# A change to a kernel

A Trainium2 kernel in raw Bass. Each change is traced through the code before it is run; then its result is given, and at the end why.

## The inputs

From the reference program:

~~~python
kernel_name = 'mk_prb_d2_jaxref_r8_0aa1d8'
~~~

The reference program's inputs, by name, type and shape:

~~~text
L0_attn_hidden_states: float32 [4, 1024, 256]
L0_attn_attention_mask: int32 [2, 512]
L0_attn_ln_g: float32 [256]
L0_attn_ln_b: float32 [256]
L0_attn_Wq: float32 [256, 256]
L0_attn_bq: float32 [256]
L0_attn_Wqa: float32 [256, 256]
L0_attn_bqa: float32 [256]
L0_attn_Wk: float32 [256, 256]
L0_attn_bk: float32 [256]
L0_attn_Wka: float32 [256, 256]
L0_attn_bka: float32 [256]
L0_attn_Wv: float32 [256, 256]
L0_attn_bv: float32 [256]
L0_ffn_lut: float32 [16]
L0_ffn_gate_idx: int32 [688, 256]
L0_ffn_up_idx: int32 [688, 256]
L0_ffn_down_idx: int32 [256, 688]
L1_attn_w_qkv: float32 [768, 256]
L1_attn_b_qkv: float32 [768]
L1_attn_w_o: float32 [256, 256]
L1_attn_b_o: float32 [256]
L1_ffn_gate_weight: float32 [8, 256]
L1_ffn_gate_w: float32 [8, 176, 256]
L1_ffn_up_w: float32 [8, 176, 256]
L1_ffn_down_w: float32 [8, 256, 176]
L1_ffn_sh_gate_w: float32 [352, 256]
L1_ffn_sh_up_w: float32 [352, 256]
L1_ffn_sh_down_w: float32 [256, 352]
~~~

## The kernel

This version passes the check below. Parts that the changes do not touch are left out, as marked.

~~~python
from contextlib import ExitStack
import concourse.bass as bass
from concourse import mybir
F32 = mybir.dt.float32
F32R = mybir.dt.float32r
BF16 = mybir.dt.bfloat16
I32 = mybir.dt.int32
ALU = mybir.AluOpType
ACT = mybir.ActivationFunctionType
AX = mybir.AxisListType
P = 128
B, S, D = 4, 1024, 256
# ... lines 13 to 16 left out
NT = B * S // P
# ... lines 18 to 27 left out
H, HD = 16, D // 16
# ... lines 29 to 33 left out
PART = 3
VW = 32
LANE = 32
def wait(eng, sem, value):
    if not isinstance(value, int) or value > 0:
        eng.wait_ge(sem, value)
# ... lines 40 to 65 left out
def build(nc, a, out, stop_after=None):
    with ExitStack() as whole:
        def persistent(name, shape, dt, ctx=whole):
            return ctx.enter_context(nc.sbuf_tensor(name, shape, dt))
        def sem(name):
            return whole.enter_context(nc.semaphore(name))
# ... lines 72 to 78 left out
        pair = persistent("stat_work", [P, 4, NT], F32)
# ... lines 80 to 91 left out
        if stop_after in (0, 1):
            block = whole.enter_context(nc.Block())
            @block.sync
            def _(sp):
                sp.dma_start(out.rearrange("b (n p) d -> p (b n) d", p=P), x_sb[:]).then_inc(stored, 16)
                sp.wait_ge(stored, 16)
def prepare_and_run_layer0(nc, a, scope, sem, x_sb, ident, mean, var, rstd, shift, stat_raw, eps_col, x_loaded):
    def sb(name, shape, dt, ctx=scope):
        return ctx.enter_context(nc.sbuf_tensor(name, shape, dt))
# ... lines 101 to 113 left out
    with ExitStack() as ctx:
# ... lines 115 to 140 left out
        def _(sp):
# ... lines 142 to 150 left out
        def _(act):
# ... lines 152 to 170 left out
        def _(pool):
# ... lines 172 to 177 left out
        def _(dve):
# ... lines 179 to 226 left out
        def _(pe):
            pe.wait_ge(w_loaded, 5 * 16)
            pe.wait_ge(small_loaded, 8 * 16)
            for i in (WQ, WK, WV):
                for c in range(KD):
                    for k in range(KD):
                        ins = pe.matmul(pb_bias[:, i * KD + c:i * KD + c + 1], w_raw[:, i, k, c * P:(c + 1) * P],
# ... lines 234 to 249 left out
def run_layer0(nc, scope, sem, x_sb, ident, rstd, shift, rstd_h, shift_h, ones, bias, w_hi, w_lo, f_hi, f_lo,
               gate_up, down):
    def sb(name, shape, dt=F32):
        return scope.enter_context(nc.sbuf_tensor(name, shape, dt))
# ... lines 254 to 260 left out
    ps = scope.enter_context(nc.psum_tensor("ps0", [P, 8, 512], F32))
# ... lines 262 to 280 left out
    def _(pe):
        def transposes(m, first=False):
            for t in range(2 * KD):
# ... lines 284 to 287 left out
                for j in range(TT):
                    ins = pe.transpose(ring[:, t, j * P:(j + 1) * P], tok[:, j, k * P:(k + 1) * P], ident[:])
                ins.then_inc(xt_ps, 1)
        def projection(i, first, hi, lo):
            for c in range(KD):
                for k in range(KD):
                    o = slice(c * P, (c + 1) * P)
                    ins = split3(pe, proj[:, c, :], w_hi[:, i, k, o], w_lo[:, i, k, o], hi[:, first + k, :],
                                 lo[:, first + k, :], k == 0, k == KD - 1)
                ins.then_inc(proj_ps, 1)
        def gate_and_up(n, c):
# ... lines 299 to 302 left out
            for w in range(2):
                for k in range(KD):
                    ins = split3(pe, ring[0:F0C[c], r + w, :], gate_up(f_hi, w, k, c), gate_up(f_lo, w, k, c),
                                 xt_hi[:, k, :], xt_lo[:, k, :], k == 0, k == KD - 1)
                ins.then_inc(gu_ps, 1)
        def down_chunk(n, c):
# ... lines 309 to 312 left out
            for j in range(TT):
# ... lines 314 to 319 left out
                ins = pe.matmul(acc[:, j, :], hid_hi[f, c % 2, t], down(f_lo, c), start=False, stop=False,
# ... lines 321 to 323 left out
        def body(n, u, last):
            wait(pe, xt_hi_ok, n * 4 + 4)
            wait(pe, xt_lo_ok, n * 4 + 4)
            wait(pe, attn_ok, n * KD)
            projection(WQ, KD, xt_hi, xt_lo)
            gate_and_up(n, 0)
            gate_and_up(n, 1)
            wait(pe, chi_ok, n * 2 * KD + KD)
            wait(pe, clo_ok, n * 2 * KD + KD)
            projection(WQA, 0, c_hi, c_lo)
            gate_and_up(n, 2)
            wait(pe, exp_ok, n * 2 * KD + KD)
            projection(WK, KD, xt_hi, xt_lo)
            down_chunk(n, 0)
            gate_and_up(n, 3)
            down_chunk(n, 1)
            gate_and_up(n, 4)
            down_chunk(n, 2)
            wait(pe, chi_ok, n * 2 * KD + 2 * KD)
            wait(pe, clo_ok, n * 2 * KD + 2 * KD)
            projection(WKA, 0, c_hi, c_lo)
            gate_and_up(n, 5)
            down_chunk(n, 3)
            wait(pe, exp_ok, n * 2 * KD + 2 * KD)
            projection(WV, KD, xt_hi, xt_lo)
            if not last:
                transposes(n + 1)
            down_chunk(n, 4)
            down_chunk(n, 5)
            wait(pe, attn_ok, n * KD + KD)
            for j in range(TT):
                for k in range(KD):
                    ins = pe.matmul(acc[:, j, k * P:(k + 1) * P], mixed[:, k, j * P:(j + 1) * P], ident[:],
                                    start=False, stop=(k == KD - 1 and j % 2 == 1), skip_group_check=True)
                if j % 2:
                    ins.then_inc(acc_ps, 1)
        steps(pe, body)
    @block.scalar
    def _(act):
# ... lines 363 to 378 left out
        def hidden_high(n, c):
# ... lines 380 to 383 left out
            act.activation(hid_hi[f, c % 2, :], hid[f, c % 2, :], ACT.Copy).then_inc(hid_hi_ok, 1)
        def exponentials(n, which, i):
            for c in range(KD):
                wait(act, proj_ps, n * 5 * KD + (3 * KD if which else KD) + c + 1)
                act.activation(e_sb[:, c, :], proj[:, c, :], ACT.Exp, scale=SCALE0,
                               bias=bias[:, i, c:c + 1]).then_inc(exp_ok, 1)
        twice_normalised(0)
        transposed(0)
        def body(n, u, last):
            for c in range(KD):
                wait(act, proj_ps, n * 5 * KD + c + 1)
                act.activation(q_sb[:, c, :], proj[:, c, :], ACT.Identity, bias=bias[:, WQ, c:c + 1]).then_inc(q_ok, 1)
            if not last:
                twice_normalised(n + 1)
            silu_of(n, 0)
            silu_of(n, 1)
            hidden_high(n, 0)
            hidden_high(n, 1)
            exponentials(n, 0, WQA)
            silu_of(n, 2)
            hidden_high(n, 2)
            silu_of(n, 3)
            silu_of(n, 4)
            hidden_high(n, 3)
            for c in range(KD):
                wait(act, mixed_ok, n * KD + c + 1)
                act.activation(c_hi[:, c, :], mixed[:, c, :], ACT.Copy).then_inc(chi_ok, 1)
            hidden_high(n, 4)
            exponentials(n, 1, WKA)
            silu_of(n, 5)
            hidden_high(n, 5)
            if not last:
                transposed(n + 1)
        steps(act, body)
    @block.gpsimd
    def _(pool):
        def hidden_low(n, c):
            wait(pool, hid_hi_ok, n * C0 + c + 1)
            f = slice(0, F0C[c])
            pool.tensor_tensor(hid_lo[f, c % 2, :], hid[f, c % 2, :], hid_hi[f, c % 2, :],
                               ALU.subtract).then_inc(hid_lo_ok, 1)
        def body(n, u, last):
            hidden_low(n, 0)
            hidden_low(n, 1)
            for c in range(KD):
                wait(pool, exp_ok, n * 2 * KD + c + 1)
                pool.tensor_tensor(q_sb[:, c, :], q_sb[:, c, :], e_sb[:, c, :], ALU.mult).then_inc(times_ok, 1)
            hidden_low(n, 2)
            hidden_low(n, 3)
            hidden_low(n, 4)
            for c in range(KD):
                wait(pool, exp_ok, n * 2 * KD + KD + c + 1)
                pool.tensor_tensor(q_sb[:, c, :], mixed[:, c, :], e_sb[:, c, :], ALU.mult).then_inc(times_ok, 1)
            hidden_low(n, 5)
        steps(pool, body)
    @block.vector
    def _(dve):
# ... lines 441 to 446 left out
        def transposed_low(m):
            for t in range(2 * KD):
                wait(dve, xt_hi_ok, m * 4 + t + 1)
                dve.tensor_tensor(xt_lo[:, t, :], ring[:, t, :], xt_hi[:, t, :], ALU.subtract).then_inc(xt_lo_ok, 1)
# ... lines 451 to 477 left out
        def body(n, u, last):
# ... lines 479 to 481 left out
            for c in range(KD):
                wait(dve, chi_ok, n * 2 * KD + c + 1)
                dve.tensor_tensor(c_lo[:, c, :], q_sb[:, c, :], c_hi[:, c, :], ALU.subtract).then_inc(clo_ok, 1)
# ... lines 485 to 500 left out
            for c in range(KD):
                wait(dve, chi_ok, n * 2 * KD + KD + c + 1)
                dve.tensor_tensor(c_lo[:, c, :], mixed[:, c, :], c_hi[:, c, :], ALU.subtract).then_inc(clo_ok, 1)
# ... lines 504 to 541 left out
def load_layer1(nc, a, ctx, sem, x_sb, mean, var, rstd, shift, stat_raw, eps_col, gu_hi, gu_lo, dn_hi, dn_lo, qkv_hi,
# ... lines 543 to 550 left out
        sem(n) for n in names.split())
# ... lines 552 to 557 left out
    def _(sp):
        sp.dma_start(qkv[:], a["w_qkv"].rearrange("(k p) o -> p k o", p=P)).then_inc(qkv_loaded, 16)
        sp.dma_start(rt[:], a["router"].rearrange("(k p) o -> p k o", p=P)).then_inc(qkv_loaded, 16)
        for w, (routed_w, shared_w) in enumerate((("gate_w", "sh_gate"), ("up_w", "sh_up"))):
            for k in range(KD):
# ... lines 563 to 565 left out
                sp.dma_start(gu[:, w, k, shared], a[shared_w][rows, :]).then_inc(gu_loaded, 16)
    @block.scalar
    def _(act):
# ... lines 569 to 579 left out
        act.activation(qkv_hi[:], qkv[:], ACT.Copy).then_inc(hi_ok, 1)
        act.activation(rt_hi[:], rt[:], ACT.Copy).then_inc(hi_ok, 1)
        wait(act, gu_loaded, 8 * 16)
        for w in range(2):
            for k in range(KD):
                act.activation(gu_hi[:, w, k, :], gu[:, w, k, :], ACT.Copy).then_inc(hi_ok, 1)
        wait(act, dn_loaded, (1 + C1 - CX) * 16)
        for h in range(2):
            c = slice(h * C1 // 2, (h + 1) * C1 // 2)
            act.activation(dn_hi[:, c, :], dn[:, c, :], ACT.Copy).then_inc(hi_ok, 1)
# ... lines 590 to 593 left out
    def _(pool):
# ... lines 595 to 612 left out
        pool.tensor_tensor(gu_lo[:, 1, 1, :], gu[:, 1, 1, :], gu_hi[:, 1, 1, :], ALU.subtract).then_inc(lo_pool, 1)
        wait(pool, hi_ok, 8)
        c = slice(C1 // 2, C1)
        pool.tensor_tensor(dn_lo[:, c, :], dn[:, c, :], dn_hi[:, c, :], ALU.subtract).then_inc(lo_pool, 1)
        wait(pool, lo_pool, 2)
    @block.vector
    def _(dve):
        stats_of(dve)
        wait(dve, hi_ok, 1)
        dve.tensor_tensor(qkv_lo[:], qkv[:], qkv_hi[:], ALU.subtract).then_inc(lo_dve, 1)
        wait(dve, hi_ok, 2)
        dve.tensor_tensor(rt_lo[:], rt[:], rt_hi[:], ALU.subtract).then_inc(lo_dve, 1)
        for i, (w, k) in enumerate(((0, 0), (0, 1), (1, 0))):
            wait(dve, hi_ok, 3 + i)
            dve.tensor_tensor(gu_lo[:, w, k, :], gu[:, w, k, :], gu_hi[:, w, k, :], ALU.subtract).then_inc(lo_dve, 1)
        wait(dve, hi_ok, 7)
        c = slice(0, C1 // 2)
        dve.tensor_tensor(dn_lo[:, c, :], dn[:, c, :], dn_hi[:, c, :], ALU.subtract).then_inc(lo_dve, 1)
# ... lines 631 to 637 left out
def layer1_steps(nc, scope, sem, x_sb, ident, rstd, shift, scratch, gu_hi, gu_lo, dn_hi, dn_lo, qkv_hi, qkv_lo,
                 rt_hi, rt_lo, expert_of, before8, before4, w_parts, bv_row, bo_row, qk_bias):
    def sb(name, shape, dt=F32):
        return scope.enter_context(nc.sbuf_tensor(name, shape, dt, side="right"))
# ... lines 642 to 655 left out
    ps = scope.enter_context(nc.psum_tensor("ps1", [P, 8, 512], F32))
# ... lines 657 to 663 left out
    (xtok, xt_ps, xt_hi_ok, xt_lo_ok, logits_ok, route, exp_ok, w_ready, turned_ps, w_turned_ok, qk_ps, part1, rest_ok, part2,
     part3, v_ps, v_ok, gu_ps, silu_ok, prod_ok, spread_ps, weighted_ok, hid_hi_ok, hid_lo_ok, down_ok,
     x2_ok, out_ok, ones_ok, ident_bf_ok) = (sem(n) for n in names)
# ... lines 667 to 684 left out
    def _(pe):
        def transposes(m, k):
# ... lines 687 to 692 left out
            for j in range(TT):
                ins = pe.transpose(misc[:, j * P:(j + 1) * P], x_tok[:, j, k * P:(k + 1) * P], ident[:])
            ins.then_inc(xt_ps, 1)
        def router(m, par):
            wait(pe, xt_hi_ok, m * KD + KD)
            wait(pe, xt_lo_ok, m * KD + KD)
            for j in range(TT):
                t = slice(j * P, (j + 1) * P)
                for k in range(KD):
# ... lines 702 to 705 left out
                    ins = pe.matmul(logits[:, j, :], xt_hi[:, par, k, t], rt_lo[:, k, :], start=False,
                                    stop=(k == KD - 1), skip_group_check=True)
            ins.then_inc(logits_ok, 1)
        def gate_and_up(n, par, i):
# ... lines 710 to 718 left out
            for w in range(2):
                for k in range(KD):
                    ins = split3(pe, ring[0:F1C[c], r + w, :], gu_hi[:, w, k, f], gu_lo[:, w, k, f],
                                 xt_hi[:, par, k, :], xt_lo[:, par, k, :], k == 0, k == KD - 1)
                ins.then_inc(gu_ps, 1)
# ... lines 724 to 728 left out
        def down_chunk(n, i):
# ... lines 730 to 735 left out
            for j in range(TT):
# ... lines 737 to 741 left out
                ins = pe.matmul(acc[:, j, :], hid_hi[f, i % 2, t], dn_lo[f, c, :], start=False, stop=(i == C1 - 1),
                                skip_group_check=True)
            ins.then_inc(down_ok, 1)
# ... lines 745 to 748 left out
        def body(n, par, last):
            wait(pe, silu_ok, n * C1)
            wait(pe, prod_ok, n * C1)
            for c in range(NQK):
                o = slice(c * P, (c + 1) * P)
                for k in range(KD):
                    ins = split3(pe, ring[:, c, :], qkv_hi[:, k, o], qkv_lo[:, k, o], xt_hi[:, par, k, :],
                                 xt_lo[:, par, k, :], k == 0, k == KD - 1)
                ins.then_inc(qk_ps, 1)
            for h in range(2):
                wait(pe, rest_ok, n * NQK + h + 1)
                o = slice(2 * D, 3 * D)
                for jj in range(2):
                    j = 2 * h + jj
                    t, dst = slice(j * P, (j + 1) * P), ring[:, h, jj * D:(jj + 1) * D]
                    for k in range(KD):
                        pe.matmul(dst, xt_hi[:, par, k, t], qkv_hi[:, k, o], start=(jj == 0 and k == 0), stop=False,
                                  skip_group_check=True)
                        pe.matmul(dst, xt_lo[:, par, k, t], qkv_hi[:, k, o], start=False, stop=False,
                                  skip_group_check=True)
                        ins = pe.matmul(dst, xt_hi[:, par, k, t], qkv_lo[:, k, o], start=False, stop=(k == KD - 1),
                                        skip_group_check=True)
                ins.then_inc(v_ps, 1)
            for i in range(C1):
                gate_and_up(n, par, i)
                if i == C1 - CX:
                    wait(pe, w_ready, n + 1)
                    for j in range(TT):
                        ins = pe.transpose(turned[:, j * P:(j + 1) * P], w_parts[:, j, :], ident_bf[:])
                    ins.then_inc(turned_ps, 1)
                if i >= 2:
                    down_chunk(n, i - 2)
                if ORDER1[i] < CX:
                    spread_weights(n, ORDER1[i])
                if i in TURN_AT and not last:
                    transposes(n + 1, TURN_AT.index(i))
            down_chunk(n, C1 - 2)
            if not last:
                router(n + 1, 1 - par)
            down_chunk(n, C1 - 1)
        steps(pe, body)
    @block.scalar
    def _(act):
        def transposed(m, par, k):
            wait(act, xt_ps, m * KD + k + 1)
            act.activation(xt_hi[:, par, k, :], misc, ACT.Copy).then_inc(xt_hi_ok, 1)
# ... lines 795 to 798 left out
        def second_part(n, c):
            wait(act, rest_ok, n * NQK + c + 1)
            act.activation(parts[:, c, 1, :], rest[:, c, :], ACT.Copy).then_inc(part2, 1)
# ... lines 802 to 811 left out
        def hidden_high(n, i):
# ... lines 813 to 818 left out
            act.activation(hid_hi[f, i % 2, :], hid[f, i % 2, :], ACT.Copy).then_inc(hid_hi_ok, 1)
        for k in range(KD):
            transposed(0, 0, k)
        def body(n, par, last):
            first_part(n, 0)
            first_part(n, 1)
            for c in range(2, NQK):
                second_part(n, c - 2)
                first_part(n, c)
            second_part(n, NQK - 2)
            second_part(n, NQK - 1)
            wait(act, route, n + 1)
            act.activation(score[:], logit[:], ACT.Exp).then_inc(exp_ok, 1)
            silu_of(n, 0)
            for i in range(1, C1):
                silu_of(n, i)
                hidden_high(n, i - 1)
                if i - 1 in TURN_AT and not last:
                    transposed(n + 1, 1 - par, TURN_AT.index(i - 1))
            hidden_high(n, C1 - 1)
        steps(act, body)
    @block.gpsimd
    def _(pool):
        pool.memset(v_sb[:], 0.0).then_inc(ones_ok, 1)
        wait(pool, ones_ok, 1)
        pool.memset(v_sb[:, :, :, HD:HD + 1], 1.0).then_inc(ones_ok, 1)
        wait(pool, ones_ok, 2)
        def hidden_low(n, i):
            wait(pool, hid_hi_ok, n * C1 + i + 1)
            f = slice(0, F1C[ORDER1[i]])
            pool.tensor_tensor(hid_lo[f, i % 2, :], hid[f, i % 2, :], hid_hi[f, i % 2, :],
                               ALU.subtract).then_inc(hid_lo_ok, 1)
        def body(n, par, last):
            for c in range(NQK):
                wait(pool, part2, n * NQK + c + 1)
                pool.tensor_tensor(parts[:, c, 2, :], rest[:, c, :], parts[:, c, 1, :],
                                   ALU.subtract).then_inc(part3, 1)
            for i in range(C1):
                hidden_low(n, i)
            for h in range(TT // 2):
                wait(pool, x2_ok, n * 2 + h + 1)
                t = bass.ds(n * TT + 2 * h, 2)
                pool.tensor_tensor(x_sb[:, t, :], x_sb[:, t, :],
                                   bo_row[:].rearrange("p (o d) -> p o d", o=1).broadcast_to([P, 2, D]),
                                   ALU.add).then_inc(out_ok, 1)
        steps(pool, body)
        wait(pool, out_ok, 2 * NB)
    @block.sync
    def _(sp):
        def store(b, u, base):
            for c in range(NQK):
                wait(sp, part3, base * NQK + c + 1)
# ... lines 871 to 873 left out
                sp.dma_start(dst.rearrange("b r p t -> p (b r) t"), parts[:, c, :, :]).then_inc(parts_out[c], 16)
            wait(sp, v_ok, base * 2 + 2)
            sp.dma_start(scratch["v"][bass.ds(base * TT, TT), :, :].rearrange("n p f -> p n f"),
                         v_sb[:].rearrange("p n h w -> p n (h w)")).then_inc(v_out, 16)
        with sp.Fori(0, B) as b:
            for u in range(S // BLK):
                store(b, u, b * (S // BLK) + u)
        wait(sp, v_out, NB * 16)
        for p in parts_out:
            wait(sp, p, NB * 16)
    @block.vector
    def _(dve):
        wait(dve, ones_ok, 2)
# ... lines 887 to 893 left out
        def transposed_low(m, par, k):
            wait(dve, xt_hi_ok, m * KD + k + 1)
            dve.tensor_tensor(xt_lo[:, par, k, :], misc, xt_hi[:, par, k, :], ALU.subtract).then_inc(xt_lo_ok, 1)
# ... lines 897 to 906 left out
        def ranks(chain, out_rank, values, before, n, g):
# ... lines 908 to 915 left out
            chain(dve.tensor_reduce(out_rank[:], ab, AX.X, ALU.add))
# ... lines 917 to 919 left out
        def chain_of(n):
            def chain(ins, needed=True):
                ins.then_inc(chained, 1)
# ... lines 923 to 928 left out
        def route_groups(n):
            chain = chain_of(n)
            wait(dve, exp_ok, n + 1)
            chain(dve.tensor_reduce(total[:], score[:], AX.X, ALU.add))
# ... lines 933 to 945 left out
        def route_weights(n):
# ... lines 947 to 949 left out
            for r in range(PART):
                part = w_parts[:, :, r * LANE:r * LANE + NX]
                if r < PART - 1:
                    chain(dve.tensor_copy(part, w_rest[:]))
                    chain(dve.tensor_tensor(w_rest[:], w_rest[:], part, ALU.subtract))
# ... lines 955 to 960 left out
        def body(n, par, last):
            done[0] = 1
            wait(dve, logits_ok, n + 1)
            dve.tensor_reduce(top[:], logits, AX.X, ALU.max).then_inc(chained, 1)
            wait(dve, chained, n * ROUTE_STEPS + 1)
            dve.tensor_tensor(logit[:], logits, top[:].rearrange("p (t a) -> p t a", a=1).broadcast_to([P, TT, NX]),
                              ALU.subtract).then_inc(route, 1)
            for c in range(NQK):
                wait(dve, part1, n * NQK + c + 1)
                wait(dve, part3, (n - 1) * NQK + c + 1)
                dve.scalar_tensor_tensor(rest[:, c, :], ring[:, c, :], qk_bias[:, c:c + 1], parts[:, c, 0, :],
                                         ALU.add, ALU.subtract).then_inc(rest_ok, 1)
            for h in range(2):
# ... lines 974 to 977 left out
                dve.tensor_tensor(v_sb[:, 2 * h:2 * h + 2, :, 0:HD], src,
                                  bv_row[:].rearrange("p (o h d) -> p o h d", o=1, h=H).broadcast_to([P, 2, H, HD]),
                                  ALU.add).then_inc(v_ok, 1)
            route_groups(n)
            for i in range(C1):
# ... lines 983 to 993 left out
                if i == TURN_AT[0] - 2 and not last:
                    normalised(n + 1)
                if i in TURN_AT and not last:
                    transposed_low(n + 1, 1 - par, TURN_AT.index(i))
            for h in range(TT // 2):
                wait(dve, down_ok, n * C1 + C1)
                t = bass.ds(n * TT + 2 * h, 2)
                dve.tensor_tensor(x_sb[:, t, :], x_sb[:, t, :], acc[:, 2 * h:2 * h + 2, :], ALU.add).then_inc(x2_ok, 1)
        steps(dve, body)
        wait(dve, x2_ok, 2 * NB)
HG = 4
NHG = H // HG
# ... lines 1006 to 1019 stand in the diff
PER_BATCH = sum(len(t) for t in TASKS.values())
def task_number(b, hg, task, arg):
    before = sum(len(TASKS[g]) for g in range(hg)) + [t[1:] for t in TASKS[hg]].index((task, arg))
    return b * PER_BATCH + before + 1 - CARRIED - (1 if isinstance(b, int) and b == B else 0)
def run_layer1_attention(nc, a, scope, sem, x_sb, ident, scratch, out):
    def sb(name, shape, dt=F32):
# ... lines 1026 to 1038 stand in the diff
    ps = scope.enter_context(nc.psum_tensor("ps2", [P, 8, 512], F32))
    scores = ps[:, 0:4, :].rearrange("p (u j) n -> p u j n", u=2)
    maxima, o_ps, spare = ps[:, 4:6, :], ps[:, 6, :], ps[:, 7, :]
    qk_in = [sem(f"at_qk_in{i}") for i in range(NHG)]
    v_in = [sem(f"at_v_in{i}") for i in range(NHG)]
    names = ("at_wo_in at_wo_hi at_wo_lo at_ones at_ident at_scores_ps at_exp at_pv at_max_ps at_reduced at_o_out "
             "at_spare_ps at_spare_done at_split at_m_in at_inv at_high at_out").split()
    (wo_in, wo_hi_ok, wo_lo_ok, ones_ok, ident_ok, scores_ps, exp_ok, pv_ok, max_ps, reduced, o_out, spare_ps,
     spare_done, split_ok, m_in, inv_ok, high_ok, out_done) = (sem(n) for n in names)
    TAIL = [(task, arg) for _, task, arg in TASKS[0][:CARRIED]]
    block = scope.enter_context(nc.Block())
    def batches(eng, body):
        body(0, False)
        with eng.Fori(1, B - 1) as b:
            body(b, False)
        body(B - 1, True)
    def tasks_at(b, hg, s):
        for i, (at, task, arg) in enumerate(TASKS[hg]):
            carried = isinstance(b, int) and b == 0 and hg == 0 and i < CARRIED
            ended = isinstance(b, int) and b == B - 1 and hg == NHG - 1 and task == "maxima"
# ... lines 1059 to 1068 stand in the diff
    def _(sp):
        sp.dma_start(wo[:], a["w_o"].rearrange("(k p) o -> p k o", p=P)).then_inc(wo_in, 16)
        def load_qk(b, hg):
            for i, parts in enumerate(SLOTS):
                for name, stack, part in zip(("q_parts", "k_parts"), (q_stack, k_stack), parts):
                    src = scratch[name][bass.ds(b, 1), part, hg * HG * HD:(hg + 1) * HG * HD, :]
                    sp.dma_start(stack[i * HD:(i + 1) * HD, hg, :, :],
                                 src.rearrange("b (h d) t -> d (b h) t", h=HG)).then_inc(qk_in[hg], 16)
        def load_v(b, hg):
            src = scratch["v"][bass.ds(b * KT, KT), :, hg * HG * VW:(hg + 1) * HG * VW]
            sp.dma_start(v_cur[:, hg, :, :], src.rearrange("n p f -> p n f")).then_inc(v_in[hg], 16)
        def turn_maxima(number, hg):
            sp.wait_ge(spare_done, number + 1)
            for r in range(PART):
                n = UNITS // 2
                sp.dma_start(q_stack[ROWS + r:ROWS + r + 1, hg, :, :].rearrange("o j (q t) -> o (j q) t", t=P),
                             m_rows[r * n:(r + 1) * n, :]).then_inc(m_in, 16)
        load_qk(0, 0)
        load_v(0, 0)
        load_qk(0, 1)
        turn_maxima(0, 0)
        def store(b, hg, half, o):
            sp.wait_ge(spare_done, task_number(b, hg, "project", (half, o)) + 1)
            t = bass.ds(b * KT + (2 * o if half == 0 else 2 * o - 4), 2)
            sp.dma_start(out.rearrange("b (n p) d -> p (b n) d", p=P)[:, t, :], x_sb[:, t, :]).then_inc(out_done, 16)
        def body(b, last):
# ... lines 1095 to 1101 stand in the diff
                    load_v(b + (hg + 1) // NHG, (hg + 1) % NHG)
                for s in range(STEPS):
                    for task, arg in tasks_at(b, hg, s):
                        if task == "project":
                            store(b, hg, *arg)
                        if task == "maxima":
                            turn_maxima(task_number(b, hg, task, arg), (hg + 1) % NHG)
        batches(sp, body)
        for o in range(2):
            store(B, 0, 1, o)
        sp.wait_ge(out_done, 4 * B * 16)
    @block.gpsimd
# ... lines 1114 to 1130 stand in the diff
            j, qt, kh = unit(u)
            wait(pe, reduced, g * UNITS + u - 1)
# ... lines 1133 to 1148 stand in the diff
            if task == "turn":
                done = (b * NHG + hg) * 2 + (1 if arg == 0 else 0)
                pe.wait_ge(o_out, done)
                for t in range(4):
                    ins = pe.transpose(spare[:, t * P:(t + 1) * P], o_sb[:, t * P:(t + 1) * P], ident[:])
            elif task == "maxima":
                pe.wait_ge(split_ok, b * NHG + hg + 2)
                ins = pe.transpose(spare[0:PART * UNITS // 2, 0:P // 2].bitcast(BF16),
                                   m_parts[:].rearrange("p r n -> p (r n)"), ident_b[:])
            elif task == "features":
                half, k = arg
                for t in range(4):
                    ins = pe.transpose(spare[:, t * P:(t + 1) * P], att[:, 4 * half + t, k * P:(k + 1) * P], ident[:])
            else:
                half, o = arg
                for tt in range(2):
                    t, dst = slice((2 * o + tt) * P, (2 * o + tt + 1) * P), spare[:, tt * D:(tt + 1) * D]
                    for k in range(KD):
                        pe.matmul(dst, at_hi[:, k, t], wo_hi[:, k, :], start=(tt == 0 and k == 0), stop=False,
                                  skip_group_check=True)
                        pe.matmul(dst, at_lo[:, k, t], wo_hi[:, k, :], start=False, stop=False, skip_group_check=True)
                        ins = pe.matmul(dst, at_hi[:, k, t], wo_lo[:, k, :], start=False, stop=(k == KD - 1),
                                        skip_group_check=True)
            ins.then_inc(spare_ps, 1)
        pe.wait_ge(ones_ok, 1)
        pe.wait_ge(ident_ok, 1)
        pe.wait_ge(wo_lo_ok, 1)
        pe.wait_ge(qk_in[0], 2 * len(SLOTS) * 16)
        for u in range(UNITS):
            max_block(0, 0, u)
        pe.wait_ge(split_ok, 1)
# ... lines 1180 to 1202 stand in the diff
        for task, arg in TAIL:
            spare_task(task_number(B, 0, task, arg), B, 0, task, arg)
    @block.scalar
    def _(act):
# ... lines 1207 to 1219 stand in the diff
            else:
                before = (b, hg - 1) if hg else (b - 1, NHG - 1)
                act.wait_ge(spare_ps, task_number(*before, "turn", 0) + 1)
            act.activation(o_sb[:], o_ps[:], ACT.Copy).then_inc(o_out, 1)
# ... lines 1224 to 1241 stand in the diff
            if task == "features":
                high(task_number(B, 0, task, arg), arg)
    @block.vector
    def _(dve):
# ... lines 1246 to 1269 stand in the diff
                h = (b * NHG + hg) * 2 + (0 if arg == 0 else -1)
                src = spare[:, :].rearrange("p (t j w) -> p t j w", t=4, j=HG)
                dve.reciprocal(inv[:], src[:, :, :, HD]).then_inc(inv_ok, 1)
                dve.wait_ge(inv_ok, h + 1)
                g = hg if arg == 0 else (hg - 1) % NHG
                half = arg
                dst = att[:, 4 * half:4 * half + 4, g * HG * HD:(g + 1) * HG * HD]
# ... lines 1277 to 1285 stand in the diff
                dve.tensor_tensor(at_lo[:, k, :], spare[:, :], at_hi[:, k, :], ALU.subtract).then_inc(spare_done, 1)
            else:
                half, o = arg
                tile = bass.ds(b * KT + 4 * half - (KT if half else 0) + 2 * o, 2)
# ... lines 1290 to 1310 stand in the diff
_T = {"L0_attn_Wq": "Wq", "L0_attn_Wk": "Wk", "L0_attn_Wv": "Wv", "L0_attn_Wqa": "Wqa", "L0_attn_Wka": "Wka",
      "L0_ffn_gate_idx": "gate_idx", "L0_ffn_up_idx": "up_idx", "L0_ffn_down_idx": "down_idx",
      "L1_attn_w_qkv": "w_qkv", "L1_attn_w_o": "w_o", "L1_ffn_gate_weight": "router", "L1_ffn_gate_w": "gate_w",
      "L1_ffn_up_w": "up_w", "L1_ffn_down_w": "down_w", "L1_ffn_sh_gate_w": "sh_gate", "L1_ffn_sh_up_w": "sh_up",
      "L1_ffn_sh_down_w": "sh_down"}
_COLUMNS = {"L0_attn_bq": "bq", "L0_attn_bk": "bk", "L0_attn_bv": "bv", "L0_attn_bqa": "bqa", "L0_attn_bka": "bka",
            "L0_attn_ln_g": "ln_g", "L0_attn_ln_b": "ln_b", "L1_attn_b_qkv": "b_qkv"}
_ROWS = {"L0_ffn_lut": "lut", "L1_attn_b_qkv": "b_qkv_row", "L1_attn_b_o": "b_o"}
def lay_out(inputs):
    import numpy as _np
    laid = {"x": _np.ascontiguousarray(inputs["L0_attn_hidden_states"]).reshape(B * S, D)}
    for name, short in _T.items():
        laid[short] = _np.ascontiguousarray(_np.swapaxes(_np.asarray(inputs[name]), -1, -2))
# ... lines 1324 to 1339 left out
~~~

## The check

Each version is built for the chip and then run in the instruction-level simulator with its race detector on. The run must end, and the outputs must be finite and agree with the reference within bounds. A version can fail by a data race, a semaphore race, a deadlock, NaN or inf, wrong values, a read of memory that it has not written, or a refusal by the build. The simulator fills memory that was never written with NaN and refuses most reads of bytes that still belong to an earlier tile.

## Change 1, to the kernel above

~~~diff
--- before.py
+++ after.py
@@ -1006,14 +1006,15 @@
 NG = B * NHG
 KT = S // P
 HALF = S // 2
-STEPS = 2 * KT * 2
+STEPS = 2 * KT
 UNITS = HG * KT * 2
-LEAD = 8
+PER_STEP = UNITS // STEPS
+LEAD = 3
 ROWS = 6 * HD
 SLOTS = ((0, 0), (1, 0), (2, 0), (0, 1), (1, 1), (0, 2))
-TASKS = {hg: [(2, "turn", 1), (18, "turn", 0), (26, "maxima", 0)] for hg in range(NHG)}
-TASKS[0] += [(5, "features", (1, 0)), (7, "features", (1, 1)), (10, "project", (1, 0)), (12, "project", (1, 1))]
-TASKS[NHG - 1] += [(20, "features", (0, 0)), (21, "features", (0, 1)), (22, "project", (0, 0)), (24, "project", (0, 1))]
+TASKS = {hg: [(1, "turn", 1), (9, "turn", 0), (13, "maxima", 0)] for hg in range(NHG)}
+TASKS[0] += [(2, "features", (1, 0)), (3, "features", (1, 1)), (5, "project", (1, 0)), (6, "project", (1, 1))]
+TASKS[NHG - 1] += [(10, "features", (0, 0)), (11, "features", (0, 1)), (12, "project", (0, 0)), (14, "project", (0, 1))]
 for tasks in TASKS.values():
     tasks.sort()
 CARRIED = 5
@@ -1026,13 +1027,13 @@
         return scope.enter_context(nc.sbuf_tensor(name, shape, dt))
     q_stack, k_stack = (sb(n, [P, NHG, HG, S], BF16) for n in ("q_stack", "k_stack"))
     v_cur = sb("v_cur", [P, NHG, KT, HG * VW])
-    probs = sb("probs", [P, 2, 2, HALF])
+    probs = sb("probs", [P, 2, HG, HALF])
     o_sb = sb("o_sb", [P, HALF])
     att = sb("att", [P, KT, D])
     at_hi, at_lo = sb("at_hi", [P, KD, HALF], F32R), sb("at_lo", [P, KD, HALF], F32R)
     wo, wo_hi, wo_lo = sb("wo", [P, KD, D]), sb("wo_hi", [P, KD, D], F32R), sb("wo_lo", [P, KD, D], F32R)
     inv = sb("inv", [P, 4, HG])
-    half_max, neg_max, m_rest = sb("half_max", [P, UNITS]), sb("neg_max", [P, UNITS // 2]), sb("m_rest", [P, UNITS // 2])
+    half_max, neg_max, m_rest = sb("half_max", [P, 2, UNITS]), sb("neg_max", [P, UNITS // 2]), sb("m_rest", [P, UNITS // 2])
     m_parts = sb("m_parts", [P, PART, UNITS // 2], BF16)
     m_rows = sb("m_rows", [PART * UNITS // 2, P], BF16)
     ident_b = sb("ident_b", [P, P], BF16)
@@ -1059,10 +1060,10 @@
             if at == s and not carried and not ended:
                 yield task, arg
     def max_units(b, hg, s, last):
-        ahead, u = (1, s + LEAD) if s < STEPS - LEAD else (2, s + LEAD - STEPS)
+        ahead, at = (1, s + LEAD) if s < STEPS - LEAD else (2, s + LEAD - STEPS)
         if last and hg + ahead >= NHG:
             return []
-        return [(b * NHG + hg + ahead, (hg + ahead) % NHG, 2 * u + i) for i in range(2)]
+        return [(b * NHG + hg + ahead, (hg + ahead) % NHG, PER_STEP * at + i) for i in range(PER_STEP)]
     def unit(u):
         return u // (2 * KT), u // 2 % KT, u % 2
     @block.sync
@@ -1095,7 +1096,7 @@
             for hg in range(NHG):
                 g = b * NHG + hg
                 if not (last and hg >= NHG - 2):
-                    wait(sp, scores_ps, (g - 1) * STEPS)
+                    wait(sp, scores_ps, (g - 1) * STEPS * 2)
                     load_qk(b + (hg + 2) // NHG, (hg + 2) % NHG)
                 if not (last and hg == NHG - 1):
                     wait(sp, pv_ok, (g - 2) * STEPS)
@@ -1114,17 +1115,39 @@
     def _(pool):
         pool.memset(k_stack[ROWS:P, :, :, :], 1.0).then_inc(ones_ok, 1)
         pool.wait_ge(ones_ok, 1)
+        in_split = sem("at_in_split")
+        def split_maxima(g, hg):
+            halves = half_max[:, hg % 2, :].rearrange("p (n k) -> p n k", k=2)
+            pool.wait_ge(reduced, g * UNITS + UNITS)
+            pool.tensor_tensor(neg_max[:], halves[:, :, 0], halves[:, :, 1], ALU.min).then_inc(in_split, 1)
+            pool.wait_ge(in_split, g * 5 + 1)
+            pool.tensor_copy(m_parts[:, 0, :], neg_max[:]).then_inc(in_split, 1)
+            pool.wait_ge(in_split, g * 5 + 2)
+            pool.tensor_tensor(m_rest[:], neg_max[:], m_parts[:, 0, :], ALU.subtract).then_inc(in_split, 1)
+            pool.wait_ge(in_split, g * 5 + 3)
+            pool.tensor_copy(m_parts[:, 1, :], m_rest[:]).then_inc(in_split, 1)
+            pool.wait_ge(in_split, g * 5 + 4)
+            pool.tensor_tensor(neg_max[:], m_rest[:], m_parts[:, 1, :], ALU.subtract).then_inc(in_split, 1)
+            pool.wait_ge(in_split, g * 5 + 5)
+            pool.tensor_copy(m_parts[:, 2, :], neg_max[:]).then_inc(split_ok, 1)
+        def body(b, last):
+            for hg in range(NHG):
+                if not (last and hg == NHG - 1):
+                    pool.wait_ge(scores_ps, (b * NHG + hg) * STEPS * 2 + 1)
+                    split_maxima(b * NHG + hg + 1, (hg + 1) % NHG)
+        split_maxima(0, 0)
+        batches(pool, body)
     @block.tensor
     def _(pe):
-        def score_block(b, hg, t, s):
-            if s == 0:
+        def score_block(b, hg, t, s, pair):
+            if s == 0 and pair == 0:
                 pe.wait_ge(qk_in[hg], (b + 1) * 2 * len(SLOTS) * 16)
                 pe.wait_ge(m_in, (b * NHG + hg + 1) * PART * 16)
-            wait(pe, exp_ok, t - 1)
-            half, kt, pair = s // (2 * KT), s // 2 % KT, s % 2
+            wait(pe, exp_ok, 2 * t + pair - 1)
+            half, kt = s // KT, s % KT
             for jj in range(2):
                 j = 2 * pair + jj
-                ins = pe.matmul(scores[:, s % 2, jj, :], k_stack[0:ROWS + PART, hg, j, kt * P:(kt + 1) * P],
+                ins = pe.matmul(scores[:, pair, jj, :], k_stack[0:ROWS + PART, hg, j, kt * P:(kt + 1) * P],
                                 q_stack[0:ROWS + PART, hg, j, half * HALF:(half + 1) * HALF], start=True, stop=True)
             ins.then_inc(scores_ps, 1)
         def max_block(g, hg, u):
@@ -1133,16 +1156,15 @@
             pe.matmul(maxima[:, u % 2, :], q_stack[0:ROWS, hg, j, qt * P:(qt + 1) * P],
                       k_stack[0:ROWS, hg, j, kh * HALF:(kh + 1) * HALF], start=True, stop=True).then_inc(max_ps, 1)
         def weighted_values(b, hg, t, s):
-            half, kt, pair = s // (2 * KT), s // 2 % KT, s % 2
+            half, kt = s // KT, s % KT
             if s == 0:
                 pe.wait_ge(v_in[hg], (b + 1) * 16)
-            if kt == 0 and pair == 0:
+            if kt == 0:
                 wait(pe, o_out, (b * NHG + hg) * 2 + half)
-            pe.wait_ge(exp_ok, t + 1)
-            for jj in range(2):
-                j = 2 * pair + jj
+            pe.wait_ge(exp_ok, 2 * t + 2)
+            for j in range(HG):
                 ins = pe.matmul(o_ps[32 * j:32 * j + VW, :], v_cur[:, hg, kt, j * VW:(j + 1) * VW],
-                                probs[:, s % 2, jj, :], start=(kt == 0), stop=(kt == KT - 1))
+                                probs[:, s % 2, j, :], start=(kt == 0), stop=(kt == KT - 1))
             ins.then_inc(pv_ok, 1)
         def spare_task(n, b, hg, task, arg):
             wait(pe, spare_done, n)
@@ -1180,23 +1202,33 @@
         pe.transpose(spare[0:PART * UNITS // 2, 0:P // 2].bitcast(BF16), m_parts[:].rearrange("p r n -> p (r n)"),
                      ident_b[:]).then_inc(spare_ps, 1)
         pe.wait_ge(qk_in[1], 2 * len(SLOTS) * 16)
-        for u in range(2 * LEAD):
+        for u in range(PER_STEP * LEAD):
             max_block(1, 1, u)
-        score_block(0, 0, 0, 0)
+        for pair in range(2):
+            score_block(0, 0, 0, 0, pair)
         def body(b, last):
             for hg in range(NHG):
                 g = b * NHG + hg
                 for s in range(STEPS):
                     t = g * STEPS + s
-                    if s < STEPS - 1:
-                        score_block(b, hg, t + 1, s + 1)
-                    elif not (last and hg == NHG - 1):
-                        score_block(b + (hg + 1) // NHG, (hg + 1) % NHG, t + 1, 0)
-                    for mg, mh, u in max_units(b, hg, s, last):
-                        if u == 0:
-                            pe.wait_ge(qk_in[mh], (b + (hg + 2) // NHG + 1) * 2 * len(SLOTS) * 16)
-                        max_block(mg, mh, u)
+                    units = max_units(b, hg, s, last)
+                    def next_scores(pair):
+                        if s < STEPS - 1:
+                            score_block(b, hg, t + 1, s + 1, pair)
+                        elif not (last and hg == NHG - 1):
+                            score_block(b + (hg + 1) // NHG, (hg + 1) % NHG, t + 1, 0, pair)
+                    def next_maxima(i):
+                        if units:
+                            max_block(*units[i])
+                    if units and units[0][2] == 0:
+                        pe.wait_ge(qk_in[units[0][1]], (b + (hg + 2) // NHG + 1) * 2 * len(SLOTS) * 16)
+                    next_scores(0)
+                    next_maxima(0)
+                    next_scores(1)
+                    next_maxima(1)
+                    next_maxima(2)
                     weighted_values(b, hg, t, s)
+                    next_maxima(3)
                     for task, arg in tasks_at(b, hg, s):
                         spare_task(task_number(b, hg, task, arg), b, hg, task, arg)
         batches(pe, body)
@@ -1207,13 +1239,14 @@
         act.wait_ge(wo_in, 16)
         act.activation(wo_hi[:], wo[:], ACT.Copy).then_inc(wo_hi_ok, 1)
         def exponentials(t, s):
-            act.wait_ge(scores_ps, t + 1)
-            wait(act, pv_ok, t - 1)
-            act.activation(probs[:, s % 2, :, :], scores[:, s % 2, :, :], ACT.Exp,
-                           scale=1.0 / HD ** 0.5).then_inc(exp_ok, 1)
+            for pair in range(2):
+                act.wait_ge(scores_ps, 2 * t + pair + 1)
+                wait(act, pv_ok, t - 1)
+                act.activation(probs[:, s % 2, 2 * pair:2 * pair + 2, :], scores[:, pair, :, :], ACT.Exp,
+                               scale=1.0 / HD ** 0.5).then_inc(exp_ok, 1)
         def take_out(b, hg, half):
             h = (b * NHG + hg) * 2 + (0 if half == 0 else -1)
-            act.wait_ge(pv_ok, (h + 1) * (STEPS // 2))
+            act.wait_ge(pv_ok, (h + 1) * KT)
             if half == 0:
                 if not (isinstance(b, int) and b == 0 and hg == 0):
                     act.wait_ge(spare_ps, task_number(b, hg, "turn", 1) + 1)
@@ -1224,18 +1257,25 @@
         def high(n, arg):
             act.wait_ge(spare_ps, n + 1)
             act.activation(at_hi[:, arg[1], :], spare[:, :], ACT.Copy).then_inc(high_ok, 1)
+        def maxima_out(g, n):
+            act.wait_ge(spare_ps, n + 1)
+            wait(act, m_in, g * PART * 16)
+            act.activation(m_rows[:], spare[0:PART * UNITS // 2, 0:P // 2].bitcast(BF16), ACT.Copy).then_inc(spare_done, 1)
+        maxima_out(0, 0)
         def body(b, last):
             for hg in range(NHG):
                 g = b * NHG + hg
                 for s in range(STEPS):
                     exponentials(g * STEPS + s, s)
-                    if s == STEPS // 2:
+                    if s == KT:
                         take_out(b, hg, 0)
                     if s == 0 and not (isinstance(b, int) and b == 0 and hg == 0):
                         take_out(b, hg, 1)
-                    for task, arg in tasks_at(b, hg, s):
+                    for task, arg in tasks_at(b, hg, s - 1):
                         if task == "features":
                             high(task_number(b, hg, task, arg), arg)
+                        if task == "maxima":
+                            maxima_out(g + 1, task_number(b, hg, task, arg))
         batches(act, body)
         take_out(B, 0, 1)
         for task, arg in TAIL:
@@ -1246,24 +1286,9 @@
         dve.tensor_copy(ident_b[:], ident[:]).then_inc(ident_ok, 1)
         dve.wait_ge(wo_hi_ok, 1)
         dve.tensor_tensor(wo_lo[:], wo[:], wo_hi[:], ALU.subtract).then_inc(wo_lo_ok, 1)
-        in_split = sem("at_in_split")
-        def reduce_block(g, u):
+        def reduce_block(g, hg, u):
             dve.wait_ge(max_ps, g * UNITS + u + 1)
-            dve.tensor_reduce(half_max[:, u:u + 1], maxima[:, u % 2, :], AX.X, ALU.max, negate=True).then_inc(reduced, 1)
-        def split_maxima(g):
-            halves = half_max[:].rearrange("p (n k) -> p n k", k=2)
-            dve.wait_ge(reduced, g * UNITS + UNITS)
-            dve.tensor_tensor(neg_max[:], halves[:, :, 0], halves[:, :, 1], ALU.min).then_inc(in_split, 1)
-            dve.wait_ge(in_split, g * 5 + 1)
-            dve.tensor_copy(m_parts[:, 0, :], neg_max[:]).then_inc(in_split, 1)
-            dve.wait_ge(in_split, g * 5 + 2)
-            dve.tensor_tensor(m_rest[:], neg_max[:], m_parts[:, 0, :], ALU.subtract).then_inc(in_split, 1)
-            dve.wait_ge(in_split, g * 5 + 3)
-            dve.tensor_copy(m_parts[:, 1, :], m_rest[:]).then_inc(in_split, 1)
-            dve.wait_ge(in_split, g * 5 + 4)
-            dve.tensor_tensor(neg_max[:], m_rest[:], m_parts[:, 1, :], ALU.subtract).then_inc(in_split, 1)
-            dve.wait_ge(in_split, g * 5 + 5)
-            dve.tensor_copy(m_parts[:, 2, :], neg_max[:]).then_inc(split_ok, 1)
+            dve.tensor_reduce(half_max[:, hg % 2, u:u + 1], maxima[:, u % 2, :], AX.X, ALU.max, negate=True).then_inc(reduced, 1)
         def spare_task(n, b, hg, task, arg):
             dve.wait_ge(spare_ps, n + 1)
             if task == "turn":
@@ -1277,9 +1302,6 @@
                 dve.tensor_tensor(dst.rearrange("p t (j d) -> p t j d", j=HG), src[:, :, :, 0:HD],
                                   inv[:].rearrange("p t (j o) -> p t j o", o=1).broadcast_to([P, 4, HG, HD]),
                                   ALU.mult).then_inc(spare_done, 1)
-            elif task == "maxima":
-                dve.wait_ge(m_in, (b * NHG + hg + 1) * PART * 16)
-                dve.tensor_copy(m_rows[:], spare[0:PART * UNITS // 2, 0:P // 2].bitcast(BF16)).then_inc(spare_done, 1)
             elif task == "features":
                 half, k = arg
                 dve.wait_ge(high_ok, 4 * b + 2 * half + k + 1 - (4 if half else 0))
@@ -1290,21 +1312,17 @@
                 dve.tensor_tensor(x_sb[:, tile, :], x_sb[:, tile, :],
                                   spare[:, :].rearrange("p (t d) -> p t d", t=2), ALU.add).then_inc(spare_done, 1)
         for u in range(UNITS):
-            reduce_block(0, u)
-        split_maxima(0)
-        dve.wait_ge(spare_ps, 1)
-        dve.tensor_copy(m_rows[:], spare[0:PART * UNITS // 2, 0:P // 2].bitcast(BF16)).then_inc(spare_done, 1)
-        for u in range(2 * LEAD):
-            reduce_block(1, u)
+            reduce_block(0, 0, u)
+        for u in range(PER_STEP * LEAD):
+            reduce_block(1, 1, u)
         def body(b, last):
             for hg in range(NHG):
                 for s in range(STEPS):
-                    if s == STEPS - LEAD and not (last and hg == NHG - 1):
-                        split_maxima(b * NHG + hg + 1)
-                    for g, _, u in max_units(b, hg, s, last):
-                        reduce_block(g, u)
+                    for unit_of in max_units(b, hg, s, last):
+                        reduce_block(*unit_of)
                     for task, arg in tasks_at(b, hg, s):
-                        spare_task(task_number(b, hg, task, arg), b, hg, task, arg)
+                        if task != "maxima":
+                            spare_task(task_number(b, hg, task, arg), b, hg, task, arg)
         batches(dve, body)
         for task, arg in TAIL:
             spare_task(task_number(B, 0, task, arg), B, 0, task, arg)
~~~

### Trace

1. The diff in order.
   - Constants: `STEPS` 32→16, `PER_STEP = 4`, `LEAD` 8→3, new `TASKS` positions.
   - `probs` becomes [P,2,4,512]. `half_max` becomes [P,2,64].
   - `max_units` yields four units per step.
   - The SP wait on `scores_ps` becomes `(g - 1) * STEPS * 2`.
   - `split_maxima` moves from Vector to GpSimd, with `in_split`, `split_ok` and a new `scores_ps` wait.
   - PE: `score_block` takes `pair`, `weighted_values` covers four heads, and maxima are interleaved with scores.
   - ACT: two exponentials per step, tasks taken at `s - 1`, and new `maxima_out` writing `m_rows`.
   - Vector: `reduce_block` picks `hg % 2`, and the maxima task is dropped.

2. Scores banks. `scores[:, pair]` is written by block (t, pair) and last read by exponential (t-1, pair), which is increment 2(t-1)+pair+1 = 2t+pair-1. The code has `wait(pe, exp_ok, 2 * t + pair - 1)`. For t=0 nothing is awaited; t=1, pair=0 waits 1; t=255, pair=1 waits 510. These are exact.

3. `probs` slot s%2. It is rewritten at t after weighted values t-2, and `wait(act, pv_ok, t - 1)` covers t-2. The reader waits `exp_ok >= 2t+2`, both pairs. `o_ps` starts a group at kt=0 in each quadrant 32j, one open group per quadrant, so no `first_mm` clears another's bits (the Trainium skill, PSUM, zero regions). `take_out` waits `(h + 1) * KT`; at group 0, half 0 that is 8, the products of s=0..7. PE waits `o_out >= 2g+half` before overwriting. Closed.

4. Is split legal on GpSimd? `half_max`, `neg_max`, `m_rest` and `m_parts` are all SBUF; the PSUM source of `m_rows` went to ACT, which may read PSUM at bf16. Each dependent Pool instruction has an `in_split` wait. Five increments per group match g*5+1..g*5+5.

5. Can Vector overwrite `half_max` while Pool reads it? Group g+2 shares group g's slot. Its first unit comes at group g, s=13 (at = 13+3-16 = 0). PE had earlier passed `m_in >= (g+1)*48` for group g's scores, and `m_in` follows `spare_done`, then the transpose, then `split_ok` for g. Reduce then waits `max_ps` from that later matmul. The chain closes it.

6. `m_parts`: Pool's split for g+1 waits `scores_ps >= g*32+1`. That block is issued at group g-1, s=15, after the transpose at s=13. The Trainium skill on TensorE states that matmuls complete in program order, so the old reads are over. `m_rows`: `wait(act, m_in, g * PART * 16)` covers all earlier DMAs at their full count.

7. Do the ACT tasks at `s - 1` lose one? s-1 runs from -1 to 14 and the latest task is at 14, so none is lost. At s=13 the PE transposes maxima and ACT copies them after exponentials(14), whose scores were issued at PE step 13. PE step 15 then waits `m_in` for g+1 and can be served. No cycle there.

8. Loads. The slot for g+2 was last read by scores of g-2, finished at (g-1)*32, which is the new wait. The v slot for g+1 was last used by g-3, finished at (g-2)*16. Both fit. Max units: 12 primed, then steps 0..12 give 12..63 of group g+1, and steps 13..15 give 0..11 of g+2. PE and Vector use the same list.

9. Task numbers. Sorted, `TASKS[0]` is turn 1, features, features, project, project, turn 0, maxima. `TASKS[1]` and `TASKS[2]` have three each. `TASKS[3]` is (1 turn), (9 turn), (10 features), (11 features), (12 project (0,0)), (13 maxima), (14 project (0,1)). `PER_BATCH` = 20. `CARRIED` = 5 still names the first five tasks of group 0. The first real task, turn 0 in batch 0, has number 5+1-5 = 1, and the prologue's `maxima_out(0, 0)` gives the one `spare_done` it needs.

10. Does the numbering survive omitted tasks? `tasks_at` drops maxima when `b == B - 1 and hg == NHG - 1`. `task_number` subtracts one for this only through `(1 if isinstance(b, int) and b == B else 0)`, that is for the tail. In the old table maxima (26) was the last task of group 3, after project at 24, so only the tail followed the omission. Now project (0,1) at 14 follows the omitted maxima at 13 within batch 3.

11. By hand in batch 3, group 3; tasks in earlier groups are 7+3+3 = 13.
   - project (0,0): before = 17, number 60+17+1-5 = 73. PE waits `spare_done >= 73`; Vector's add makes it 74.
   - maxima would be number 74; it is not yielded, so neither `spare_ps` nor `spare_done` moves.
   - project (0,1): before = 19, number 75. PE executes `wait(pe, spare_done, n)` with n = 75.

12. Who can supply the 75th increment? Vector's only next task is the same project, which waits `spare_ps >= 76` while `spare_ps` stands at 74. After the prologue's `maxima_out(0, 0)`, ACT's `maxima_out` comes only from yielded maxima tasks, and that one is skipped on ACT too. SP's store waits `spare_done >= 76` and increments nothing there. `body(B - 1, True)` passes an integer 3, so the `ended` test does hold. PE blocks at step 14 of the last group.

13. Does the block spread? PE never issues step 15's products or the tail, so ACT waits in `take_out(B, 0, 1)` for `pv_ok >= 256`, and Vector and SP wait on spare counts. PE, ACT, Vector and SP are all left waiting. The tail numbers themselves, 80+0+1-5-1 = 75 upward, confirm the clash: the tail's first turn has number 75 as well.

14. Other checks. SBUF grows by about 8.25 KiB per partition; the printed attention tensors plus `x_sb` come to roughly 155 KiB, far below the limit. `spare_done` now comes from ACT and Vector, but each increment answers a separate PE `spare_ps`, and PE waits before the next, so they are ordered.

15. Weighing. The moved split, the doubled slots and the new waits close. The fault is the missing correction for project (0,1) after the dropped maxima: PE waits for 75 with 74 the most reachable, on every schedule. No race or bad value was found before that point, so the forecast is a hang in the last batch.

Verdict before the run: it deadlocks (chance of passing: 3 in 100).

### Result

The version was refused by the build.

~~~text
AssertionError: tensor_tensor on nc.gpsimd: min with in0 dt.float32, in1 dt.float32 and out dt.float32 has no Pool-engine datapath: with a floating-point out the Pool engine runs only pow, or add, subtract and mult on floating-point inputs (neuron-cc: NCC_IBIR766 "the Pool engine only supports pow/add/subtract/mult for float TensorTensor", or NCC_IXCG966 / NCC_IXCG083 when in0 is a 32- or 64-bit integer); use nc.vector.tensor_tensor
  line 91, in build: run_layer1_attention(nc, a, whole, sem, x_sb, ident, scratch, out)
  line 1114, in run_layer1_attention: @block.gpsimd
  line 1138, in _: split_maxima(0, 0)
  line 1122, in split_maxima: pool.tensor_tensor(neg_max[:], halves[:, :, 0], halves[:, :, 1], ALU.min).then_inc(in_split, 1)
~~~

## Trying a fix

The message names `split_maxima(0, 0)`: with a floating-point out, Pool's `tensor_tensor` has no datapath for `ALU.min`, only pow, add, subtract and mult. Step 4 checked memory spaces but not the operation. The change moved this line from Vector to Pool. The other two `tensor_tensor` calls there subtract, so only the minimum must return to Vector. It goes after unit 63's reduction, in place in `half_max`, whose slots already alternate. A new semaphore hands it to Pool, whose copy into `neg_max` preserves five `in_split` increments. The refusal also hides the deadlock of steps 10 to 12: project (0, 1) at 14 follows the omitted maxima at 13 and takes number 75, while `spare_done` stops at 74. At position 12 it precedes maxima and takes number 74.

~~~diff
--- before.py
+++ after.py
@@ -1015,5 +1015,5 @@
 TASKS = {hg: [(1, "turn", 1), (9, "turn", 0), (13, "maxima", 0)] for hg in range(NHG)}
 TASKS[0] += [(2, "features", (1, 0)), (3, "features", (1, 1)), (5, "project", (1, 0)), (6, "project", (1, 1))]
-TASKS[NHG - 1] += [(10, "features", (0, 0)), (11, "features", (0, 1)), (12, "project", (0, 0)), (14, "project", (0, 1))]
+TASKS[NHG - 1] += [(10, "features", (0, 0)), (11, "features", (0, 1)), (12, "project", (0, 0)), (12, "project", (0, 1))]
 for tasks in TASKS.values():
     tasks.sort()
@@ -1043,4 +1043,5 @@
     qk_in = [sem(f"at_qk_in{i}") for i in range(NHG)]
     v_in = [sem(f"at_v_in{i}") for i in range(NHG)]
+    min_ok = sem("at_min")
     names = ("at_wo_in at_wo_hi at_wo_lo at_ones at_ident at_scores_ps at_exp at_pv at_max_ps at_reduced at_o_out "
              "at_spare_ps at_spare_done at_split at_m_in at_inv at_high at_out").split()
@@ -1119,6 +1120,6 @@
         def split_maxima(g, hg):
             halves = half_max[:, hg % 2, :].rearrange("p (n k) -> p n k", k=2)
-            pool.wait_ge(reduced, g * UNITS + UNITS)
-            pool.tensor_tensor(neg_max[:], halves[:, :, 0], halves[:, :, 1], ALU.min).then_inc(in_split, 1)
+            pool.wait_ge(min_ok, g + 1)
+            pool.tensor_copy(neg_max[:], halves[:, :, 0]).then_inc(in_split, 1)
             pool.wait_ge(in_split, g * 5 + 1)
             pool.tensor_copy(m_parts[:, 0, :], neg_max[:]).then_inc(in_split, 1)
@@ -1290,4 +1291,8 @@
             dve.wait_ge(max_ps, g * UNITS + u + 1)
             dve.tensor_reduce(half_max[:, hg % 2, u:u + 1], maxima[:, u % 2, :], AX.X, ALU.max, negate=True).then_inc(reduced, 1)
+            if u == UNITS - 1:
+                halves = half_max[:, hg % 2, :].rearrange("p (n k) -> p n k", k=2)
+                dve.wait_ge(reduced, g * UNITS + UNITS)
+                dve.tensor_tensor(halves[:, :, 0], halves[:, :, 0], halves[:, :, 1], ALU.min).then_inc(min_ok, 1)
         def spare_task(n, b, hg, task, arg):
             dve.wait_ge(spare_ps, n + 1)
~~~

Vector performs the minimum and Pool keeps the copies and subtractions. Pool's reads of `half_max` finish before `split_ok`, on which the matmuls for that slot's next group depend. Thus `min_ok` needs no return wait. Project (0, 1) becomes number 74 in the last group and the tail starts at 75, matching `spare_done`. One semaphore is added and no SBUF. A further Pool restriction or a synchronisation fault hidden by the refusal remains possible, but the traced chains favour a pass. Chance of passing: 77 in 100.

The patched version passed the check.

The run confirms that the build accepts the split with its minimum on Vector, and the check passes; the patched version was not run on a chip. For the check the patch cures the fault. It gives up the minimum's move to Pool and moves project (0, 1) of the last group from step 14 to step 12. The refused version never ran, so the deadlock was not observed, and no run tested the `TASKS` hunk alone. That slip could also be mended in `task_number`, by counting the omitted maxima.

## Why change 1 failed

The deciding rule comes from the build's message: on Pool, a `tensor_tensor` with a floating-point output runs only pow, or add, subtract and mult on floating-point inputs. Legal memory and complete waits do not change that. Before the change the minimum ran on Vector, the engine that the message recommends.

The second rule is that a task's number must equal the count of tasks actually issued before it. In the old table the omitted maxima was the last task of group 3, so only the tail needed the correction.

On a chip. The build refuses this version, so no program exists and nothing reaches a chip.

The trace in hindsight. Step 4 went wrong. It asked "Is split legal on GpSimd?" and answered with "all SBUF", the waits and the `in_split` count. It never tested the operator, though `ALU.min` on F32 tiles is printed in the added lines. The kernel's other printed Pool `tensor_tensor` calls use only subtract, mult and add, so the minimum was the one operator without a precedent there.

Steps 10 to 12 named a second fault, and their numbers hold on a recount. It was never run: the refusal came first, and the patched version removes both faults at once. Step 15 ranked this hang first, although a refusal by the build precedes any run.

To carry over. When instructions move to GpSimd, check each one's ALU operator together with its input and output dtypes, besides its memory and its waits: by the message, a float32 `tensor_tensor` with `ALU.min` is refused there.
